# A change to a kernel

A Trainium2 kernel in raw Bass. Each change is traced through the code before it is run; then its result is given, and at the end why.

## The inputs

The reference program's inputs, by name, type and shape:

~~~text
L0_attn_x: float32 [8, 1024, 512]
L0_attn_Wd_q_w: float32 [512, 256]
L0_attn_Wd_q_b: float32 [256]
L0_attn_Wu_q_w: float32 [256, 512]
L0_attn_Wu_q_b: float32 [512]
L0_attn_Wq_r_w: float32 [256, 512]
L0_attn_Wq_r_b: float32 [512]
L0_attn_Wk_r_w: float32 [512, 512]
L0_attn_Wk_r_b: float32 [512]
L0_attn_Wd_kv_w: float32 [512, 256]
L0_attn_Wd_kv_b: float32 [256]
L0_attn_Wu_k_w: float32 [256, 512]
L0_attn_Wu_k_b: float32 [512]
L0_attn_Wu_v_w: float32 [256, 512]
L0_attn_Wu_v_b: float32 [512]
L0_attn_Wo_w: float32 [512, 512]
L0_attn_Wo_b: float32 [512]
L0_ffn_W_r: float32 [512, 512]
L0_ffn_W_k: float32 [512, 512]
L0_ffn_W_v: float32 [512, 512]
L0_ffn_mu_r: float32 [512]
L0_ffn_mu_k: float32 [512]
~~~

## The kernel

This version passes the check below. Parts that the changes do not touch are left out, as marked.

~~~python
import itertools
from contextlib import ExitStack
import concourse.bass as bass
from concourse import mybir
F32 = mybir.dt.float32
F32R = mybir.dt.float32r
ALU = mybir.AluOpType
ACT = mybir.ActivationFunctionType
AX = mybir.AxisListType.X
B, S, D, H = 8, 1024, 512, 16
DL = 256
HD = D // H
P = 128
FC = D // P
LC = DL // P
HG = P // HD
NG = B * FC
CH = 512
TPC = CH // P
CPB = S // CH
TR = 2
KT = S // P
# ... lines 23 to 25 left out
def is_first(c):
    return type(c) is int and c == 0
def fold_block(nc, sem, t, w, att, drams, x_v, x_in, x_loaded, ln):
    (wdq_d, wdkv_d, wuq_d, wqr_d, wuk_d, wuv_d, wkr_d, bdq_d, bdkv_d, buq_d, bqr_d, buk_d, bkr_d, buv_d,
     cos_d, sin_d, ident_d) = drams
    with ExitStack() as ctx:
        def sb(name, shape, dt=F32):
            return ctx.enter_context(nc.sbuf_tensor(name, shape, dt))
# ... lines 34 to 110 left out
                    m = nc.tensor.transpose(ps_t[:, f % TR, s * P:(s + 1) * P], x[:, s, f * P:(f + 1) * P], t["ident"][:])
# ... lines 112 to 168 left out
        def _(dve):
            def low(i, dst, src, hi):
                dve.wait_ge(hi_done, i + 1)
                nc.vector.tensor_tensor(dst, src, hi, ALU.subtract).then_inc(lo_done, 1)
# ... lines 173 to 178 left out
                nc.vector.tensor_tensor(w["k_lo"][:, c, 0:HD], ps_a[(FC + c) % 2][:, 0:HD], w["k_hi"][:, c, 0:HD], ALU.subtract)
                dve.wait_ge(k_sum, c + 1)
                nc.vector.tensor_tensor(w["k_lo"][:, c, HD:D], k_full[:, c % 2, HD:D], w["k_hi"][:, c, HD:D],
                                        ALU.subtract).then_inc(lo_done, 1)
# ... lines 183 to 239 left out
R3 = 3
NQ = S // CH
QT = CH // P
ROWS = 3 * HD
MR = 4
HALF_TILES = HG * QT
KCS = S // CH
def tiles(half, first, last):
    return [(half, j, kc) for j in range(first, last) for kc in range(KCS)]
USE = tiles(0, 0, HALF_TILES) + tiles(1, 0, 1) + [(0, HALF_TILES, 0)] + tiles(1, 1, HALF_TILES) + [(1, HALF_TILES, 0)]
USES = len(USE)
STEPS = USES
ROWS_AT = [USE.index((half, HALF_TILES, 0)) for half in range(2)]
# ... lines 253 to 262 stand in the diff
        for qc in range(NQ):
            sp.dma_start(att["q"][r][part * HD:(part + 1) * HD, qc, :, :].bitcast(F32),
                         src[n, :, qc * CH:(qc + 1) * CH].rearrange("(a p) t -> p a t", p=HD)).then_inc(att["loaded"][r], 16)
    for part, src in enumerate((kh_d, kh_d, kl_d)):
# ... lines 267 to 269 left out
def max_product(nc, pe, att, banks, ident, m, r, loads, u):
    half, j, kc = USE[u]
    bank = banks[BANK[u]]
# ... lines 273 to 276 left out
        nc.tensor.transpose(bank[0:HALF_TILES, 0:P], att["row_max"][:, half, :], ident[:]).then_inc(att["m_scored"], 1)
# ... lines 278 to 281 left out
    nc.tensor.matmul(bank[:, :], att["q"][r][0:ROWS, half, h, q * P:(q + 1) * P],
                     att["k"][r][0:ROWS, h, kc * CH:(kc + 1) * CH], start=True, stop=True).then_inc(att["m_scored"], 1)
def max_reduce(nc, dve, att, banks, m, u):
    half, j, kc = USE[u]
    bank = banks[BANK[u]]
# ... lines 287 to 295 stand in the diff
    if j == HALF_TILES - 1 and kc == KCS - 1:
        dve.wait_ge(att["m_read"], m * USES + u + 1)
        nc.vector.reduce_max(row_max[:, half, :], part_max[:, half, :, :], AX).then_inc(att["m_rows"], 1)
def stack_max(sp, held, att, n, r, half):
# ... lines 300 to 306 stand in the diff
    NI = len(ITEMS)
    STORED = 2 * FC
    PLAIN = STORED - 2
    RING = 4
# ... lines 311 to 314 left out
    with ExitStack() as ctx:
        def sb(name, shape, dt=F32):
            return ctx.enter_context(nc.sbuf_tensor(name, shape, dt))
# ... lines 318 to 333 left out
        ps_p = [ctx.enter_context(nc.psum_tensor(f"ps_p{i}", [P, CH], F32)) for i in range(RING)]
# ... lines 335 to 348 left out
        stored = [sem(f"stored{i}") for i in range(RING)]
# ... lines 350 to 353 left out
        def _(sp):
            def body(i, last):
# ... lines 356 to 361 left out
                for par in range(CPB):
# ... lines 363 to 367 left out
                    cs = slice(par * CH, (par + 1) * CH)
# ... lines 369 to 404 left out
                    m = nc.tensor.transpose(ps_t[f % TR][:, s * P:(s + 1) * P], x_in[par][:, s, f * P:(f + 1) * P], t["ident"][:])
# ... lines 406 to 505 left out
        def _(pool):
# ... lines 507 to 511 left out
            def body(i, last):
                for par in range(CPB):
                    c = i * CPB + par
                    cs = slice(par * CH, (par + 1) * CH)
# ... lines 516 to 533 left out
        def _(dve):
# ... lines 535 to 558 left out
            def low(c, n):
                kind, g = ITEMS[n]
                bias = t["bq"] if kind == "q" else t["bk"]
                dve.wait_ge(hi_done, c * STORED + n + 1)
                nc.vector.scalar_tensor_tensor(st_lo[:, n % RING, :], ps_p[n % RING][:, :], bias[:, g:g + 1],
                                               st_hi[:, n % RING, :], ALU.add, ALU.subtract).then_inc(lo_done, 1)
# ... lines 565 to 626 left out
            body(0, False)
# ... lines 628 to 634 stand in the diff
    UT = KB * HG
    TILES = UNITS * UT
    SR = 3
    PR = 3
    ADDS = ROUNDS + 1
# ... lines 640 to 645 left out
    def is_last(n):
        return type(n) is int and n == NG - 1
    def place(e):
        return e + (e >= L_AT) + (e >= L_AT + ROUNDS * UT)
    def l_place(n, qc):
        return RUN if is_last(n) and qc == NQ - 1 else L_AT + (qc + 1) * HALF_RUN
    def taken(n, v):
        if is_first(n):
            return v + (v < L_AT)
        return n * RUN + v
# ... lines 656 to 663 stand in the diff
        pairs = sb("pairs", [P, ROUNDS, HG, CH])
        o_sb = sb("o_sb", [P, NQ, CH])
        l_sb = sb("l_sb", [P, NQ, CH])
        ps_s = [ctx.enter_context(nc.psum_tensor(f"ps_s{i}", [P, CH], F32)) for i in range(SR)]
# ... lines 668 to 672 left out
        pv_done = sem("pv_done")
        pair_done = sem("pair_done")
# ... lines 675 to 682 stand in the diff
                step(n // R3, n % R3, n)
        @block.sync
        def _(sp):
            def store_o(n, qc):
                sp.wait_ge(o_out, n * NQ + qc + 1)
                sp.sem_inc(held, 1)
                sp.dma_start(o_d[n, :, qc * CH:(qc + 1) * CH], o_sb[:, qc, :]).then_inc(o_stored[qc], 16)
            def store_l(n, qc):
# ... lines 691 to 706 stand in the diff
                if not is_last(n):
                    stack_max(sp, held, att, n + 1, (r + 1) % R3, 1)
            load_group(sp, att, scratch, 1, 1)
            for r in range(1, R3):
                sp.dma_start(ks[r][ROWS:ROWS + 1, :, :].bitcast(F32),
                             ks[0][ROWS:ROWS + 1, :, :].bitcast(F32)).then_inc(rows_set, 16)
# ... lines 713 to 720 stand in the diff
        SPREAD_FIRST = [[0] * (UT + 1) if u < 2 else [2, 1, 1, 2, 1, 1, 2, 1, 0] for u in range(UNITS)]
        SPREAD_FIRST[UNITS - 1][UT] = 1
# ... lines 723 to 725 left out
        def _(pe):
# ... lines 727 to 751 left out
            def sums(n, qc):
# ... lines 753 to 802 left out
        def _(act):
            def take_o(n, qc):
                act.wait_ge(pv_done, n * UNITS + (qc + 1) * ROUNDS)
                if not is_first(n):
                    act.wait_ge(o_stored[qc], 16 * n)
                nc.scalar.copy(o_sb[:, qc, :], ps_o[:, :]).then_inc(o_out, 1)
            def take_l(n, qc):
                v = l_place(n, qc)
                act.wait_ge(sum_done, (n * NQ + qc + 1) * SUMS)
# ... lines 812 to 817 stand in the diff
                        take_o(n, 0)
                    if u == ROUNDS + 2:
                        take_l(n, 0)
                    if u == 1 and not is_first(n):
                        take_o(n - 1, 1)
                    if u == 2 and not is_first(n):
                        take_l(n - 1, 1)
                    if u >= PR or not is_first(n):
# ... lines 826 to 831 stand in the diff
                                             ACT.Exp, scale=SCALE).then_inc(exped, 1)
                if is_last(n):
# ... lines 834 to 837 left out
        def _(pool):
            def step(i, r, n):
                for u in range(UNITS):
# ... lines 841 to 860 left out
                    if w == 3:
                        pool.wait_ge(pair_done, h * ADDS + 4)
                        nc.gpsimd.tensor_tensor(pairs[:, 3, :, :], pairs[:, 2, :, :], pairs[:, 3, :, :],
                                                ALU.add).then_inc(pair_done, 1)
            rounds(step)
# ... lines 866 to 921 stand in the diff
        ln_step = sem("mix_ln_step")
# ... lines 923 to 925 left out
        xT_done = sem("xT_done")
        half_set = sem("mix_half_set")
# ... lines 928 to 933 stand in the diff
        xr_done = sem("xr_done")
        xrh_done = sem("xrh_done")
        xrl_done = sem("xrl_done")
# ... lines 937 to 942 left out
        gate_done = sem("gate_done")
        v_done = sem("mix_v_done")
        gated = sem("gated")
# ... lines 946 to 962 stand in the diff
            with eng.Fori(1, last_i) as i:
                body(i, False)
# ... lines 965 to 998 stand in the diff
                    c = i * CPB + par
# ... lines 1000 to 1014 stand in the diff
# ... lines 1015 to 1035 left out
                        m = nc.tensor.transpose(ps_t[f][:, s * P:(s + 1) * P], xn[:, s, f * P:(f + 1) * P], t["ident"][:])
                    m.then_inc(transposed, 1)
            def body(i, last):
                for par in range(CPB):
                    c = i * CPB + par
                    more = not (last and par == CPB - 1)
# ... lines 1042 to 1047 stand in the diff
                        else:
                            pe.wait_ge(gated, (c - 1) * TPC + g + 1)
                        gs = slice(g * P, (g + 1) * P)
# ... lines 1051 to 1056 stand in the diff
                    if more:
                        transposes(c + 1)
                    pe.wait_ge(kal_done, c * FC + FC)
                    for s in range(TPC):
                        pe.wait_ge(gate_done, c * TPC + s + 1)
                        by_token(s, ka_hi, ka_lo, "v").then_inc(v_done, 1)
# ... lines 1063 to 1075 stand in the diff
                    act.wait_ge(wo_done, c * TPC)
                nc.scalar.copy(o_hi[:], o_in[:]).then_inc(oh_done, 1)
            def x_T(c, par, batch):
                for f in range(FC):
                    act.wait_ge(transposed, c * FC + f + 1)
                    if f == 0 and (type(c) is not int or c >= 2):
# ... lines 1082 to 1088 stand in the diff
                    act.wait_ge(k_done, c * FC)
                nc.scalar.copy(xk_hi[:], mixed[:]).then_inc(xkh_done, 1)
                act.wait_ge(xr_done, c + 1)
                if not is_first(c):
                    act.wait_ge(r_done, c * TPC)
                nc.scalar.copy(xr_hi[:], diff[:]).then_inc(xrh_done, 1)
            def body(i, last):
                for par in range(CPB):
# ... lines 1097 to 1103 left out
                    for g in range(FC):
                        act.wait_ge(k_done, c * FC + g + 1)
                        if g >= RELU or not is_first(c):
                            act.wait_ge(kal_done, c * FC + g + 1 - RELU)
                        nc.scalar.activation(relu[:, g % RELU, :], ps_p[g][:, :], ACT.Relu).then_inc(relu_done, 1)
                        if g >= 1:
                            square_hi(g - 1)
                    square_hi(FC - 1)
# ... lines 1112 to 1131 stand in the diff
        def _(pool):
            nc.gpsimd.memset(xT[0][:, :, 0:1], 0.0).then_inc(zero_done, 1)
            nc.gpsimd.memset(minus_half[:], -0.5).then_inc(half_set, 1)
            pool.wait_ge(half_set, 1)
            pool.wait_ge(small_loaded, 16 * 3)
            def inv_std(c):
                pool.wait_ge(ln_step, c * 3 + 3)
                nc.gpsimd.tensor_tensor(rstd[:, :], rstd[:, :], minus_half[:, :], ALU.pow).then_inc(rstd_done, 1)
# ... lines 1140 to 1146 stand in the diff
            def add_bias(c, par, s):
                if s == 0:
                    pool.wait_ge(x_loaded, 16 * (c + 1))
                nc.gpsimd.tensor_tensor(xs[par][:, s, :], x_in[:, s, :], bo[:, :], ALU.add).then_inc(xb_done, 1)
# ... lines 1151 to 1156 left out
            def body(i, last):
                for par in range(CPB):
# ... lines 1159 to 1171 left out
                    if two_more:
                        o_low(c + 2)
                    if more:
# ... lines 1175 to 1190 stand in the diff
        @block.vector
        def _(dve):
# ... lines 1193 to 1199 stand in the diff
                    dve.wait_ge(xb_done, c * TPC + s + 1)
                    dve.wait_ge(wo_done, c * TPC + s + 1)
                    nc.vector.tensor_tensor(x[:, s, :], ps_p[s][:, :], x[:, s, :], ALU.add).then_inc(x1_done, 1)
# ... lines 1203 to 1220 left out
            def shift(c, par, batch, free_bank=lambda s: None):
                dve.wait_ge(xT_done, c * FC + FC)
                if par == 0:
                    dve.wait_ge(zero_done, 1)
                else:
                    dve.wait_ge(edge_done, batch + 1)
                cur, prev = xT[par][:, :, 1:CH + 1], xT[par][:, :, 0:CH]
                nc.vector.tensor_tensor(diff[:], cur, prev, ALU.subtract).then_inc(diff_done, 1)
                dve.wait_ge(diff_done, c + 1)
                for f in range(FC):
                    v = nc.vector.scalar_tensor_tensor(mixed[:, f, :], diff[:, f, :], mu_k[:, f:f + 1], prev[:, f, :],
                                                       ALU.mult, ALU.add)
                    if f == 1:
                        free_bank(0)
                v.then_inc(xk_done, 1)
                for f in range(FC):
                    if f in (0, 2):
                        free_bank(1 + f // 2)
                    v = nc.vector.scalar_tensor_tensor(diff[:, f, :], diff[:, f, :], mu_r[:, f:f + 1], prev[:, f, :],
# ... lines 1240 to 1245 stand in the diff
                dve.wait_ge(xrh_done, c + 1)
                nc.vector.tensor_tensor(xr_lo[:], diff[:], xr_hi[:], ALU.subtract).then_inc(xrl_done, 1)
            def body(i, last):
                for par in range(CPB):
                    c = i * CPB + par
                    more = not (last and par == CPB - 1)
                    def square_lo(g):
                        dve.wait_ge(kah_done, c * FC + g + 1)
                        nc.vector.tensor_tensor(ka_lo[:, g, :], relu[:, g % RELU, :], ka_hi[:, g, :],
                                                ALU.subtract).then_inc(kal_done, 1)
                    if more:
                        norm(c + 1, 1 - par)
                    for g in range(FC):
# ... lines 1259 to 1287 stand in the diff
    def scratch(name, shape, dt):
        return nc.dram_tensor(name, shape, dt, kind="Internal").ap()
    qk = [scratch(n, (B, FC, P, S), F32) for n in ("q_hi_scratch", "q_lo_scratch", "k_hi_scratch", "k_lo_scratch")]
    v_s = scratch("v_scratch", (B, FC, P, KT, P), F32)
# ... lines 1292 to 1312 stand in the diff
            "m_read": sem("m_read"),
# ... lines 1314 to 1320 stand in the diff
                return early.enter_context(nc.sbuf_tensor(name, shape, dt))
            t["cos"] = sb("cos", [2 * HD, S])
            t["sin"] = sb("sin", [2 * HD, S])
# ... lines 1324 to 1326 left out
            t["bv"] = sb("bv", [P, D])
            w = {k: sb("w_" + k, [P, FC, P if k == "rot" else D], F32R)
# ... lines 1329 to 1335 stand in the diff
                "rstd": sb("ln_rstd", [P, TPC]), "minus_half": sb("ln_minus_half", [P, TPC]),
                "turned": early.enter_context(nc.psum_tensor("ps_turned", [P, TR, CH], F32)),
                **{k: sem(k) for k in ("ln_step", "rstd_done", "normed", "transposed", "xhi_done", "xlo_done", "half_set")},
            }
# ... lines 1340 to 1348 stand in the diff
    from concourse.bass_utils import run_bass_kernel_spmd
# ... lines 1350 to 1382 left out
~~~

## The check

Each version is built for the chip and then run in the instruction-level simulator with its race detector on. The run must end, and the outputs must be finite and agree with the reference within bounds. A version can fail by a data race, a semaphore race, a deadlock, NaN or inf, wrong values, a read of memory that it has not written, or a refusal by the build. The simulator fills memory that was never written with NaN and refuses most reads of bytes that still belong to an earlier tile.

## Change 1, to the kernel above

~~~diff
--- before.py
+++ after.py
@@ -253,10 +253,56 @@
 BANK = [(sum(j < HALF_TILES for _, j, _ in USE[:u]) + (USE[u][1] == HALF_TILES)) % MR for u in range(USES)]
 EARLIER = [max(v for v in range(-USES, u) if BANK[v] == BANK[u]) for u in range(USES)]
 LOADS = 3 * NQ + 3
-def group_buffers(att, sb, r):
-    att["q"].append(sb(f"q_stack{r}", [ROWS + 1, NQ, HG, CH], F32R))
-    att["k"].append(sb(f"k_stack{r}", [ROWS + 1, HG, S], F32R))
-    att["v"].append(sb(f"v_tiles{r}", [P, KT, P]))
+def slot_buffers(sb, r):
+    return (sb(f"q_stack{r}", [P, 2, FC, D], F32R), sb(f"k_stack{r}", [P, 2, FC, D], F32R), sb(f"v_tiles{r}", [P, KT, P]))
+def group_views(att, slot):
+    q, k, v = slot
+    att["q"].append(q[0:ROWS + 1, :, :, :])
+    att["k"].append(k[0:ROWS + 1, :, :, :].rearrange("p n f d -> p (n f d)").rearrange("p (a t) -> p a t", a=HG))
+    att["v"].append(v)
+SC = H * S // P
+def mix_buffers0(sb):
+    return {"o_hi": sb("o_hi", [P, FC, CH], F32R), "o_lo": sb("o_lo", [P, FC, CH], F32R),
+            "w_o_lo": sb("mix_w_o_lo", [P, FC, D], F32R), "x_in": sb("mix_x_in", [P, TPC, D]),
+            "bo": sb("bo", [P, D]), "gate3": sb("gate3", [P, D])}
+def mix_buffers2(sb):
+    return {**{f"w_{k}": sb(f"mix_w_{k}", [P, FC, D], F32R) for k in ("o_hi", "k_lo", "r_lo", "k_hi")},
+            "relu": sb("relu", [P, 2, CH])}
+def raw_weights0(sb):
+    return [sb(f"raw_skip{i}", [P, FC, D]) for i in range(2)] + [sb("raw_o", [P, FC, D])]
+def raw_weights2(sb):
+    return [sb("early_inverse", [P, B - 1, SC]), sb("raw_skip2", [P, FC * D - (B - 1) * SC])] + [sb(f"raw_{k}", [P, FC, D]) for k in "kr"]
+def mix_start(buffers, raw, inverse, own, sem):
+    return {
+        **{k: buffers[k][:] for k in ("o_hi", "o_lo", "x_in", "bo", "gate3", "relu")},
+        "o_in": own("o_in", [P, FC, CH]),
+        "w_hi": {k: buffers[f"w_{k}_hi"][:] for k in "ok"},
+        "w_lo": {k: buffers[f"w_{k}_lo"][:] for k in "okr"},
+        "w_raw": {k: a[:] for k, a in zip("okr", raw)},
+        "sums": buffers["relu"][:].rearrange("p r t -> p (r t)")[:, 0:(B - 1) * SC].rearrange("p (b c) -> p b c", b=B - 1),
+        "inverse": inverse[:],
+        "mu_r": own("mu_r", [P, FC]), "mu_k": own("mu_k", [P, FC]),
+        "w_loaded": {k: sem(f"w_loaded_{k}") for k in "okrv"},
+        "small_loaded": sem("small_loaded"),
+        "x_loaded": sem("mix_x_loaded"), "o_loaded": sem("o_loaded"), "inv_loaded": sem("inv_loaded"),
+        "o_div": sem("o_div"), "oh_done": sem("oh_done"), "ol_done": sem("ol_done"),
+        "w_split_hi": sem("w_split_hi"), "w_split_lo": sem("w_split_lo"),
+        "l_loaded": sem("l_loaded"), "inv_done": sem("inv_done"), "inv_stored": sem("inv_stored"),
+        "o_stored": [sem(f"o_stored{q}") for q in range(NQ)],
+        "l_stored": [sem(f"l_stored{q}") for q in range(NQ)],
+    }
+def by_batch(a):
+    return a.rearrange("(b h) t -> b (h t)", b=B).rearrange("b (p c) -> p b c", p=P)
+def load_inverse(sp, mix, inv_d, dst, b, par):
+    cs = slice(par * CH, (par + 1) * CH)
+    inv_v = inv_d.rearrange("(b g a) t -> b g a t", g=FC, a=HG)
+    for a in range(HG):
+        sp.dma_start(dst[a * HD:(a + 1) * HD, :, :].bitcast(F32),
+                     inv_v[b, :, a, cs].rearrange("(o g) t -> o g t", o=1).broadcast_to([HD, FC, CH])
+                     ).then_inc(mix["inv_loaded"], 16)
+def load_heads(sp, mix, o_d, b, par):
+    o_v = o_d.rearrange("(b g) p t -> b p g t", g=FC)
+    sp.dma_start(mix["o_in"][:], o_v[b, :, :, par * CH:(par + 1) * CH]).then_inc(mix["o_loaded"], 16)
 def load_group(sp, att, scratch, n, r):
     qh_d, ql_d, kh_d, kl_d, v_d = scratch
     for part, src in enumerate((qh_d, ql_d, qh_d)):
@@ -287,9 +333,9 @@
     part_max, row_max, neg_max = att["part_max"], att["row_max"], att["neg_max"]
     dve.wait_ge(att["m_scored"], m * USES + u + 1)
     if j == HALF_TILES:
-        if not is_first(m):
-            dve.wait_ge(att["m_stacked"][half], 16 * m)
-        nc.vector.tensor_scalar(neg_max[:, half, :], bank[0:HALF_TILES, 0:P], -1.0, None,
+        if half == 1 or not is_first(m):
+            dve.wait_ge(att["m_stacked"][1 - half], 16 * (m + half))
+        nc.vector.tensor_scalar(neg_max[:, :], bank[0:HALF_TILES, 0:P], -1.0, None,
                                 ALU.mult).then_inc(att["m_read"], 1)
         return
     nc.vector.reduce_max(part_max[:, half, j, kc:kc + 1], bank[:, :], AX).then_inc(att["m_read"], 1)
@@ -300,7 +346,7 @@
     sp.wait_ge(att["m_read"], n * USES + ROWS_AT[half] + 1)
     sp.sem_inc(held, 1)
     sp.dma_start(att["q"][r][ROWS:ROWS + 1, half, :, :].bitcast(F32).rearrange("o a t -> o (a t)"),
-                 att["neg_max"][:, half, :].bitcast(F32)).then_inc(att["m_stacked"][half], 16)
+                 att["neg_max"][:, :].bitcast(F32)).then_inc(att["m_stacked"][half], 16)
 def project_block(nc, sem, held, t, w, x_v, x_in, x_loaded, ln, att, grouped, scratch):
     qh_d, ql_d, kh_d, kl_d, v_d = scratch
     ITEMS = [("q", 1), ("q", 2), ("q", 3), ("k", 1), ("k", 2), ("k", 3), ("q", 0), ("k", 0)] + [("v", s) for s in range(TPC)]
@@ -628,7 +674,7 @@
             with dve.Fori(1, last_i) as i:
                 body(i, False)
             body(last_i, True)
-def attend_block(nc, sem, held, t, att, scratch, o_d, l_d):
+def attend_block(nc, sem, held, t, att, scratch, o_d, l_s, inv_d, slot2, mix, x_v, wo_d, wr_d, wk_d, bo_d, mur_d, muk_d):
     KB = 2
     ROUNDS = KT // KB
     UNITS = NQ * ROUNDS
@@ -656,8 +702,9 @@
     with ExitStack() as ctx:
         def sb(name, shape, dt=F32):
             return ctx.enter_context(nc.sbuf_tensor(name, shape, dt))
-        for r in range(1, R3):
-            group_buffers(att, sb, r)
+        l_d = l_s.rearrange("(n a) t -> n a t", a=HG)
+        group_views(att, slot_buffers(sb, 1))
+        group_views(att, slot2)
         qs, ks, vt, ones = att["q"], att["k"], att["v"], att["ones"]
         loaded, v_loaded, m_scored, m_read, m_stacked = (att[k] for k in ("loaded", "v_loaded", "m_scored", "m_read", "m_stacked"))
         probs = sb("probs", [P, PR, KB, HG, CH])
@@ -675,8 +722,7 @@
         joined = sem("joined")
         sum_done = sem("sum_done")
         o_out = sem("o_out")
-        o_stored = [sem(f"o_stored{q}") for q in range(NQ)]
-        l_stored = [sem(f"l_stored{q}") for q in range(NQ)]
+        o_stored, l_stored = mix["o_stored"], mix["l_stored"]
         block = ctx.enter_context(nc.Block())
         def rounds(step):
             for n in range(NG):
@@ -691,16 +737,43 @@
                 sp.wait_ge(exped, taken(n, l_place(n, qc)))
                 sp.sem_inc(held, 1)
                 sp.dma_start(l_d[n, :, qc * CH:(qc + 1) * CH], l_sb[0:P - HD + 1:HD, qc, :]).then_inc(l_stored[qc], 16)
+            def load_weight(k, src):
+                sp.dma_start(mix["w_raw"][k], src.rearrange("(c p) n -> p c n", p=P)).then_inc(mix["w_loaded"][k], 16)
+            def weights_of_the_mix():
+                for q in range(NQ):
+                    sp.wait_ge(l_stored[q], 16 * FC * (B - 1))
+                sp.dma_start(mix["sums"], by_batch(l_s)[:, 0:B - 1, :]).then_inc(mix["l_loaded"], 16)
+                for k, src in (("k", wk_d), ("r", wr_d)):
+                    load_weight(k, src)
+                sp.dma_start(mix["mu_r"][:], mur_d).then_inc(mix["small_loaded"], 16)
+                sp.dma_start(mix["mu_k"][:], muk_d).then_inc(mix["small_loaded"], 16)
+            def first_chunk_of_the_mix():
+                load_weight("o", wo_d)
+                for q in range(NQ):
+                    sp.wait_ge(o_stored[q], 16 * FC)
+                load_heads(sp, mix, o_d, 0, 0)
+                sp.dma_start(mix["bo"], bo_d.rearrange("(a n) -> a n", a=1).broadcast_to([P, D])).then_inc(mix["small_loaded"], 16)
+                sp.dma_start(mix["x_in"], x_v[0, 0]).then_inc(mix["x_loaded"], 16)
+            def first_inverse_of_the_mix():
+                sp.wait_ge(mix["inv_done"], 1)
+                sp.dma_start(by_batch(inv_d)[:, 0:B - 1, :], mix["inverse"]).then_inc(mix["inv_stored"], 16)
+                sp.wait_ge(mix["inv_stored"], 16)
+                load_inverse(sp, mix, inv_d, mix["o_lo"], 0, 0)
             def step(i, r, n):
-                if not (type(n) is int and n + 2 >= NG):
-                    if not is_first(n):
-                        sp.wait_ge(pv_done, n * UNITS)
-                        sp.sem_inc(held, 1)
+                if not is_first(n):
+                    sp.wait_ge(pv_done, n * UNITS)
+                if n + 2 < NG:
                     load_group(sp, att, scratch, n + 2, (r + 2) % R3)
+                elif n + 2 == NG:
+                    weights_of_the_mix()
+                else:
+                    first_chunk_of_the_mix()
                 if not is_first(n):
                     store_o(n - 1, 1)
                     store_l(n - 1, 1)
-                if not is_last(n):
+                if is_last(n):
+                    first_inverse_of_the_mix()
+                else:
                     stack_max(sp, held, att, n + 1, (r + 1) % R3, 0)
                 store_o(n, 0)
                 store_l(n, 0)
@@ -713,8 +786,6 @@
             rounds(step)
             store_o(NG - 1, 1)
             store_l(NG - 1, 1)
-            for s in o_stored + l_stored:
-                sp.wait_ge(s, 16 * NG)
         SPREAD = [[1] * UT + [0] for _ in range(UNITS)]
         SPREAD[ROUNDS][2] = 2
         SPREAD[UNITS - 1][UT] = 1
@@ -812,6 +883,9 @@
                 if not is_first(n):
                     act.wait_ge(l_stored[qc], 16 * n)
                 nc.scalar.copy(l_sb[:, qc, :], ps_s[v % SR][:, :]).then_inc(exped, 1)
+            def weight_high(k):
+                act.wait_ge(mix["w_loaded"][k], 16)
+                nc.scalar.copy(mix["w_hi"][k], mix["w_raw"][k]).then_inc(mix["w_split_hi"], 1)
             def step(i, r, n):
                 for u in range(UNITS):
                     if u == ROUNDS + 1:
@@ -826,6 +900,14 @@
                         act.wait_ge(pv_done, n * UNITS + u - PR + 1)
                         qc, w = divmod(u - PR, ROUNDS)
                         act.wait_ge(pair_done, (n * NQ + qc) * ADDS + w + 1)
+                    if is_last(n) and u == ROUNDS - 1:
+                        act.wait_ge(mix["inv_stored"], 16)
+                        weight_high("o")
+                    if is_last(n) and u == ROUNDS:
+                        weight_high("k")
+                    if is_last(n) and u == UNITS - 1:
+                        act.wait_ge(mix["o_div"], 1)
+                        nc.scalar.copy(mix["o_hi"], mix["o_in"][:]).then_inc(mix["oh_done"], 1)
                     for x in range(UT):
                         act.wait_ge(scored, n * TILES + u * UT + x + 1)
                         nc.scalar.activation(probs[:, (r * UNITS + u) % PR, x // HG, x % HG, :], ps_s[place(u * UT + x) % SR][:, :],
@@ -866,56 +948,57 @@
         @block.vector
         def _(dve):
             def step(i, r, n):
+                def weight_low(k, split):
+                    dve.wait_ge(mix["w_split_hi"], split)
+                    nc.vector.tensor_tensor(mix["w_lo"][k], mix["w_raw"][k], mix["w_hi"][k], ALU.subtract).then_inc(mix["w_split_lo"], 1)
                 if not is_last(n):
                     for u in range(USES):
                         max_reduce(nc, dve, att, ps_m, n + 1, u)
+                    return
+                dve.wait_ge(mix["l_loaded"], 16)
+                nc.vector.reciprocal(mix["inverse"], mix["sums"]).then_inc(mix["inv_done"], 1)
+                dve.wait_ge(mix["o_loaded"], 16)
+                dve.wait_ge(mix["inv_loaded"], 16 * HG)
+                nc.vector.tensor_tensor(mix["o_in"][:], mix["o_in"][:], mix["o_lo"].bitcast(F32), ALU.mult).then_inc(mix["o_div"], 1)
+                weight_low("o", 1)
+                weight_low("k", 2)
+                dve.wait_ge(mix["oh_done"], 1)
+                nc.vector.tensor_tensor(mix["o_lo"], mix["o_in"][:], mix["o_hi"], ALU.subtract).then_inc(mix["ol_done"], 1)
             rounds(step)
-def mix_block(nc, sem, held, t, x_d, o_d, l_d, inv_d, wo_d, wr_d, wk_d, wv_d, bo_d, mur_d, muk_d, out_d):
+def mix_block(nc, sem, held, t, mix, x_v, o_d, l_d, inv_d, wv_d, out_d):
     RELU = 2
     with ExitStack() as ctx:
         def sb(name, shape, dt=F32):
             return ctx.enter_context(nc.sbuf_tensor(name, shape, dt))
-        w_hi = {k: sb(f"mix_w_{k}_hi", [P, FC, D], F32R) for k in "okrv"}
-        w_lo = {k: sb(f"mix_w_{k}_lo", [P, FC, D], F32R) for k in "okrv"}
-        bo = sb("bo", [P, D])
-        mu_r = sb("mu_r", [P, FC])
-        mu_k = sb("mu_k", [P, FC])
-        x_in = sb("mix_x_in", [P, TPC, D])
+        w_hi = {**mix["w_hi"], **{k: sb(f"mix_w_{k}_hi", [P, FC, D], F32R)[:] for k in "rv"}}
+        w_lo = {**mix["w_lo"], "v": sb("mix_w_v_lo", [P, FC, D], F32R)[:]}
+        bo, mu_r, mu_k, x_in = mix["bo"], mix["mu_r"], mix["mu_k"], mix["x_in"]
         xs = [sb(f"xs{i}", [P, TPC, D]) for i in range(2)]
-        o_in = sb("o_in", [P, FC, CH])
-        o_hi = sb("o_hi", [P, FC, CH], F32R)
-        o_lo = sb("o_lo", [P, FC, CH], F32R)
+        o_in, o_hi, o_lo = mix["o_in"], mix["o_hi"], mix["o_lo"]
         xT = [sb(f"xT{i}", [P, FC, CH + 1]) for i in range(2)]
         diff = sb("diff", [P, FC, CH])
         mixed = sb("mixed", [P, FC, CH])
-        xn = mixed[:].rearrange("p f t -> p (f t)").rearrange("p (s d) -> p s d", s=TPC)
+        relu = mix["relu"]
+        w_raw = {**mix["w_raw"], "v": diff[:]}
+        xn = mixed
         xk_hi = sb("xk_hi", [P, FC, CH], F32R)
         xk_lo = sb("xk_lo", [P, FC, CH], F32R)
         xr_hi = sb("xr_hi", [P, FC, CH], F32R)
         xr_lo = sb("xr_lo", [P, FC, CH], F32R)
-        relu = sb("relu", [P, RELU, CH])
         ka_hi = sb("ka_hi", [P, FC, CH], F32R)
         ka_lo = sb("ka_lo", [P, FC, CH], F32R)
-        gate = sb("gate", [P, TPC, D])
+        gate_most = sb("gate", [P, TPC - 1, D])
+        gate = [gate_most[:, s, :] for s in range(TPC - 1)] + [mix["gate3"]]
         stats = sb("mix_stats", [P, TPC, 6])
         mv = sb("mix_mv", [P, TPC, 2])
         rstd = sb("mix_rstd", [P, TPC])
         minus_half = sb("mix_minus_half", [P, TPC])
         ps_t = [ctx.enter_context(nc.psum_tensor(f"mix_t{i}", [P, CH], F32)) for i in range(FC)]
         ps_p = [ctx.enter_context(nc.psum_tensor(f"mix_p{i}", [P, CH], F32)) for i in range(TPC)]
-        w_loaded = {k: sem(f"w_loaded_{k}") for k in "okrv"}
-        small_loaded = sem("small_loaded")
-        w_split_hi = sem("w_split_hi")
-        w_split_lo = sem("w_split_lo")
-        l_loaded = sem("l_loaded")
-        inv_done = sem("inv_done")
-        inv_stored = sem("inv_stored")
-        x_loaded = sem("mix_x_loaded")
-        o_loaded = sem("mix_o_loaded")
-        inv_loaded = sem("inv_loaded")
-        o_div = sem("o_div")
-        oh_done = sem("oh_done")
-        ol_done = sem("ol_done")
+        w_loaded, small_loaded, w_split_hi, w_split_lo = (mix[k] for k in ("w_loaded", "small_loaded", "w_split_hi", "w_split_lo"))
+        l_loaded, inv_done, inv_stored = (mix[k] for k in ("l_loaded", "inv_done", "inv_stored"))
+        x_loaded, o_loaded, inv_loaded = (mix[k] for k in ("x_loaded", "o_loaded", "inv_loaded"))
+        o_div, oh_done, ol_done = (mix[k] for k in ("o_div", "oh_done", "ol_done"))
         xb_done = sem("xb_done")
         wo_done = sem("wo_done")
         x1_done = sem("x1_done")
@@ -928,6 +1011,10 @@
         zero_done = sem("zero_done")
         edge_done = sem("edge_done")
         diff_done = sem("diff_done")
+        first_diff = sem("first_diff")
+        first_mixed = sem("first_mixed")
+        first_hi = sem("first_hi")
+        first_lo = sem("first_lo")
         xk_done = sem("xk_done")
         xkh_done = sem("xkh_done")
         xkl_done = sem("xkl_done")
@@ -946,17 +1033,11 @@
         out_done = sem("out_done")
         out_stored = sem("out_stored")
         block = ctx.enter_context(nc.Block())
-        x_v = x_d.rearrange("b (h s p) d -> b h p s d", h=CPB, p=P)
         out_v = out_d.rearrange("b (h s p) d -> b h p s d", h=CPB, p=P)
-        o_v = o_d.rearrange("(b g) p t -> b p g t", g=FC)
         ORDER = "okrv"
-        staging = {"o": x_in, "k": xs[1], "r": diff, "v": mixed}
-        SC = H * S // P
-        sums = gate[:].rearrange("p s d -> p (s d)")[:, 0:B * SC].rearrange("p (b c) -> p b c", b=B)
-        inv = relu[:].rearrange("p r t -> p (r t)")[:, 0:B * SC].rearrange("p (b c) -> p b c", b=B)
-        def by_batch(a):
-            return a.rearrange("(b h) t -> b (h t)", b=B).rearrange("b (p c) -> p b c", p=P)
-        inv_v = inv_d.rearrange("(b g a) t -> b g a t", g=FC, a=HG)
+        sums, inv = (gate[s][:, 0:SC].rearrange("p (b c) -> p b c", b=1) for s in range(2))
+        first_inverse = ka_lo
+        first_mix = xT[1][:, :, 1:CH + 1]
         last_i = B - 1
         def chunks(eng, body):
             body(0, False)
@@ -965,34 +1046,16 @@
             body(last_i, True)
         @block.sync
         def _(sp):
-            def load_o(b, par, o_too=True):
-                cs = slice(par * CH, (par + 1) * CH)
-                if o_too:
-                    sp.dma_start(o_in[:], o_v[b, :, :, cs]).then_inc(o_loaded, 16)
-                for a in range(HG):
-                    sp.dma_start(o_lo[a * HD:(a + 1) * HD, :, :].bitcast(F32),
-                                 inv_v[b, :, a, cs].rearrange("(o g) t -> o g t", o=1).broadcast_to([HD, FC, CH])
-                                 ).then_inc(inv_loaded, 16)
-            sp.dma_start(sums, by_batch(l_d)).then_inc(l_loaded, 16)
-            sp.dma_start(o_in[:], o_v[0, :, :, 0:CH]).then_inc(o_loaded, 16)
-            sp.wait_ge(inv_done, 1)
-            sp.dma_start(by_batch(inv_d)[:, 0:1, :], inv[:, 0:1, :]).then_inc(inv_stored, 16)
-            for k, src in zip(ORDER, (wo_d, wk_d, wr_d, wv_d)):
-                sp.dma_start(staging[k][:], src.rearrange("(c p) n -> p c n", p=P)).then_inc(w_loaded[k], 16)
-                if k == "o":
-                    sp.wait_ge(inv_stored, 16)
-                    load_o(0, 0, o_too=False)
-                    sp.dma_start(bo[:], bo_d.rearrange("(a n) -> a n", a=1).broadcast_to([P, D])).then_inc(small_loaded, 16)
-                    sp.dma_start(mu_r[:], mur_d).then_inc(small_loaded, 16)
-                    sp.dma_start(mu_k[:], muk_d).then_inc(small_loaded, 16)
-                    sp.wait_ge(w_split_lo, 1)
-                    sp.dma_start(x_in[:], x_v[0, 0]).then_inc(x_loaded, 16)
-            sp.wait_ge(wo_done, TPC)
-            load_o(0, 1)
+            load_heads(sp, mix, o_d, 0, 1)
+            load_inverse(sp, mix, inv_d, first_inverse, 0, 1)
+            sp.dma_start(diff[:], wv_d.rearrange("(c p) n -> p c n", p=P)).then_inc(w_loaded["v"], 16)
+            for stored in mix["l_stored"] + mix["o_stored"]:
+                sp.wait_ge(stored, 16 * NG)
+            sp.dma_start(sums, by_batch(l_d)[:, B - 1:B, :]).then_inc(l_loaded, 16)
             sp.wait_ge(xb_done, TPC)
             sp.dma_start(x_in[:], x_v[0, 1]).then_inc(x_loaded, 16)
             sp.wait_ge(inv_done, 2)
-            sp.dma_start(by_batch(inv_d)[:, 1:B, :], inv[:, 1:B, :]).then_inc(inv_stored, 16)
+            sp.dma_start(by_batch(inv_d)[:, B - 1:B, :], inv).then_inc(inv_stored, 16)
             sp.wait_ge(inv_stored, 32)
             def body(i, last):
                 for par in range(CPB):
@@ -1000,15 +1063,17 @@
                     if not last:
                         sp.wait_ge(wo_done, c * TPC + 2 * TPC)
                         sp.sem_inc(held, 1)
-                        load_o(i + 1, par)
+                        load_heads(sp, mix, o_d, i + 1, par)
+                        load_inverse(sp, mix, inv_d, o_lo, i + 1, par)
                         sp.wait_ge(xb_done, c * TPC + 2 * TPC)
                         sp.sem_inc(held, 1)
                         sp.dma_start(x_in[:], x_v[i + 1, par]).then_inc(x_loaded, 16)
                     sp.wait_ge(out_done, c * TPC + TPC)
                     sp.sem_inc(held, 1)
-                    sp.dma_start(out_v[i, par], gate[:]).then_inc(out_stored, 16)
+                    sp.dma_start(out_v[i, par, :, 0:TPC - 1, :], gate_most[:]).then_inc(out_stored, 16)
+                    sp.dma_start(out_v[i, par, :, TPC - 1, :], gate[TPC - 1]).then_inc(out_stored, 16)
             chunks(sp, body)
-            sp.wait_ge(out_stored, 16 * B * CPB)
+            sp.wait_ge(out_stored, 32 * B * CPB)
         @block.tensor
         def _(pe):
             def product(out, stat_hi, stat_lo, mov_hi, mov_lo):
@@ -1042,6 +1107,8 @@
                     if more:
                         project(c + 1)
                     pe.wait_ge(xkl_done, c + 1)
+                    if is_first(c):
+                        pe.wait_ge(w_split_lo, 2)
                     for g in range(FC):
                         if more:
                             pe.wait_ge(x1_done, (c + 1) * TPC + g + 1)
@@ -1051,6 +1118,8 @@
                         product(ps_p[g][:, :], lambda f: w_hi["k"][:, f, gs], lambda f: w_lo["k"][:, f, gs],
                                 lambda f: xk_hi[:, f, :], lambda f: xk_lo[:, f, :]).then_inc(k_done, 1)
                     pe.wait_ge(xrl_done, c + 1)
+                    if is_first(c):
+                        pe.wait_ge(w_split_lo, len(ORDER))
                     for s in range(TPC):
                         pe.wait_ge(relu_done, c * TPC + s + 1)
                         by_token(s, xr_hi, xr_lo, "r").then_inc(r_done, 1)
@@ -1063,13 +1132,12 @@
             pe.wait_ge(w_split_lo, 1)
             project(0)
             transposes(0)
-            pe.wait_ge(w_split_lo, len(ORDER))
             chunks(pe, body)
         @block.scalar
         def _(act):
             def weights_high(k):
                 act.wait_ge(w_loaded[k], 16)
-                nc.scalar.copy(w_hi[k][:], staging[k][:]).then_inc(w_split_hi, 1)
+                nc.scalar.copy(w_hi[k], w_raw[k]).then_inc(w_split_hi, 1)
             def o_high(c):
                 act.wait_ge(o_div, c + 1)
                 if not is_first(c):
@@ -1082,7 +1150,15 @@
                         act.wait_ge(xr_done, c - 1)
                         if par == 0:
                             act.wait_ge(edge_done, batch)
+                    elif f == 0 and c == 1:
+                        act.wait_ge(xkl_done, 1)
                     nc.scalar.copy(xT[par][:, f, 1:CH + 1], ps_t[f][:, :]).then_inc(xT_done, 1)
+            def first_highs():
+                for f in range(FC):
+                    act.wait_ge(*((xk_done, 1) if f == FC - 1 else (first_mixed, f + 1)))
+                    nc.scalar.copy(xk_hi[:, f, :], first_mix[:, f, :]).then_inc(xkh_done if f == FC - 1 else first_hi, 1)
+                act.wait_ge(xr_done, 1)
+                nc.scalar.copy(xr_hi[:], diff[:]).then_inc(xrh_done, 1)
             def highs(c):
                 act.wait_ge(xk_done, c + 1)
                 if not is_first(c):
@@ -1112,20 +1188,18 @@
                     for s in range(TPC):
                         act.wait_ge(r_done, c * TPC + s + 1)
                         if s == 0 and not is_first(c):
-                            act.wait_ge(out_stored, 16 * c)
-                        nc.scalar.activation(gate[:, s, :], ps_p[s][:, :], ACT.Sigmoid).then_inc(gate_done, 1)
+                            act.wait_ge(out_stored, 32 * c)
+                        nc.scalar.activation(gate[s], ps_p[s][:, :], ACT.Sigmoid).then_inc(gate_done, 1)
                     if more:
                         x_T(c + 1, 1 - par, i + par)
                         if not (last and par == CPB - 2):
                             o_high(c + 2)
                         highs(c + 1)
-            weights_high("o")
-            o_high(0)
-            for k in ORDER[1:]:
+            for k in ORDER[2:]:
                 weights_high(k)
+            o_high(1)
             x_T(0, 0, 0)
-            o_high(1)
-            highs(0)
+            first_highs()
             act.wait_ge(inv_stored, 32)
             chunks(act, body)
         @block.gpsimd
@@ -1140,7 +1214,8 @@
             def divide(c):
                 pool.wait_ge(o_loaded, 16 * (c + 1))
                 pool.wait_ge(inv_loaded, 16 * HG * (c + 1))
-                nc.gpsimd.tensor_tensor(o_in[:], o_in[:], o_lo[:].bitcast(F32), ALU.mult).then_inc(o_div, 1)
+                inverse = first_inverse[:] if type(c) is int and c == 1 else o_lo
+                nc.gpsimd.tensor_tensor(o_in[:], o_in[:], inverse.bitcast(F32), ALU.mult).then_inc(o_div, 1)
             def o_low(c):
                 pool.wait_ge(oh_done, c + 1)
                 nc.gpsimd.tensor_tensor(o_lo[:], o_in[:], o_hi[:], ALU.subtract).then_inc(ol_done, 1)
@@ -1175,16 +1250,16 @@
                         pool.wait_ge(xr_done, c + 2)
                     for s in range(TPC):
                         pool.wait_ge(gated, c * TPC + s + 1)
-                        nc.gpsimd.tensor_tensor(gate[:, s, :], gate[:, s, :], xs[par][:, s, :], ALU.add).then_inc(out_done, 1)
+                        nc.gpsimd.tensor_tensor(gate[s], gate[s], xs[par][:, s, :], ALU.add).then_inc(out_done, 1)
                         if two_more:
                             pool.wait_ge(out_done, c * TPC + s + 1)
                             add_bias(c + 2, par, s)
             for s in range(TPC):
                 add_bias(0, 0, s)
+            divide(1)
             inv_std(0)
+            o_low(1)
             edge(0)
-            divide(1)
-            o_low(1)
             for s in range(TPC):
                 add_bias(1, 1, s)
             chunks(pool, body)
@@ -1193,7 +1268,7 @@
             def weights_low(n):
                 k = ORDER[n]
                 dve.wait_ge(w_split_hi, n + 1)
-                nc.vector.tensor_tensor(w_lo[k][:], staging[k][:], w_hi[k][:], ALU.subtract).then_inc(w_split_lo, 1)
+                nc.vector.tensor_tensor(w_lo[k], w_raw[k], w_hi[k], ALU.subtract).then_inc(w_split_lo, 1)
             def norm(c, par):
                 x = xs[par]
                 for s in range(TPC):
@@ -1240,6 +1315,29 @@
                                                        ALU.mult, ALU.add)
                 v.then_inc(xr_done, 1)
                 free_bank(3)
+            def first_shift():
+                def low(f):
+                    dve.wait_ge(*((xkh_done, 1) if f == FC - 1 else (first_hi, f + 1)))
+                    nc.vector.tensor_tensor(xk_lo[:, f, :], first_mix[:, f, :], xk_hi[:, f, :],
+                                            ALU.subtract).then_inc(xkl_done if f == FC - 1 else first_lo, 1)
+                dve.wait_ge(zero_done, 1)
+                for f in range(FC):
+                    dve.wait_ge(xT_done, f + 1)
+                    cur, prev = xT[0][:, f, 1:CH + 1], xT[0][:, f, 0:CH]
+                    nc.vector.tensor_tensor(diff[:, f, :], cur, prev, ALU.subtract).then_inc(diff_done if f == FC - 1 else first_diff, 1)
+                    dve.wait_ge(*((diff_done, 1) if f == FC - 1 else (first_diff, f + 1)))
+                    nc.vector.scalar_tensor_tensor(first_mix[:, f, :], diff[:, f, :], mu_k[:, f:f + 1], prev,
+                                                   ALU.mult, ALU.add).then_inc(xk_done if f == FC - 1 else first_mixed, 1)
+                    if f >= 1:
+                        low(f - 1)
+                low(FC - 1)
+                for f in range(FC):
+                    v = nc.vector.scalar_tensor_tensor(diff[:, f, :], diff[:, f, :], mu_r[:, f:f + 1], xT[0][:, f, 0:CH],
+                                                       ALU.mult, ALU.add)
+                v.then_inc(xr_done, 1)
+            def first_shift_low():
+                dve.wait_ge(xrh_done, 1)
+                nc.vector.tensor_tensor(xr_lo[:], diff[:], xr_hi[:], ALU.subtract).then_inc(xrl_done, 1)
             def shift_low(c):
                 dve.wait_ge(xkh_done, c + 1)
                 nc.vector.tensor_tensor(xk_lo[:], mixed[:], xk_hi[:], ALU.subtract).then_inc(xkl_done, 1)
@@ -1259,29 +1357,21 @@
                         square_lo(g)
                     def gated_value(s):
                         dve.wait_ge(v_done, c * TPC + s + 1)
-                        nc.vector.tensor_tensor(gate[:, s, :], ps_p[s][:, :], gate[:, s, :], ALU.mult).then_inc(gated, 1)
+                        nc.vector.tensor_tensor(gate[s], ps_p[s][:, :], gate[s], ALU.mult).then_inc(gated, 1)
                     if more:
                         shift(c + 1, 1 - par, i if par == 0 else i + 1, gated_value)
                         shift_low(c + 1)
                     else:
                         for s in range(TPC):
                             gated_value(s)
-            dve.wait_ge(l_loaded, 16)
-            nc.vector.reciprocal(inv[:, 0:1, :], sums[:, 0:1, :]).then_inc(inv_done, 1)
-            weights_low(0)
-            dve.wait_ge(o_loaded, 16)
-            dve.wait_ge(inv_loaded, 16 * HG)
-            nc.vector.tensor_tensor(o_in[:], o_in[:], o_lo[:].bitcast(F32), ALU.mult).then_inc(o_div, 1)
-            dve.wait_ge(oh_done, 1)
-            nc.vector.tensor_tensor(o_lo[:], o_in[:], o_hi[:], ALU.subtract).then_inc(ol_done, 1)
+            weights_low(2)
+            dve.wait_ge(l_loaded, 32)
+            nc.vector.reciprocal(inv, sums).then_inc(inv_done, 1)
             dve.wait_ge(small_loaded, 16 * 3)
-            dve.sem_inc(held, 1)
-            for n in range(1, len(ORDER)):
-                weights_low(n)
             norm(0, 0)
-            nc.vector.reciprocal(inv[:, 1:B, :], sums[:, 1:B, :]).then_inc(inv_done, 1)
-            shift(0, 0, 0)
-            shift_low(0)
+            weights_low(3)
+            first_shift()
+            first_shift_low()
             chunks(dve, body)
 def block_program(nc, x, wdqT, bdq, wuq, buq, wqr, bqr, wkr, bkr, wdkvT, bdkv, wuk, buk, wuv, buv, wo, bo,
                   wrT, wkT, wvT, mu_r, mu_k, cos, sin, ident, out):
@@ -1292,21 +1382,27 @@
     o_s = scratch("o_scratch", (NG, P, S), F32)
     l_s = scratch("l_scratch", (NG * HG, S), F32)
     inv_s = scratch("inv_scratch", (NG * HG, S), F32)
+    x_v = x.rearrange("b (h s p) d -> b h p s d", h=CPB, p=P)
     with ExitStack() as ctx:
         def sem(name):
             return ctx.enter_context(nc.semaphore(name))
         held = sem("held")
-        t = {"ident": ctx.enter_context(nc.sbuf_tensor("ident", [P, P], F32))}
-        kept = ExitStack()
-        def keep(name, shape, dt=F32):
-            return kept.enter_context(nc.sbuf_tensor(name, shape, dt))
+        def lasting(name, shape, dt=F32):
+            return ctx.enter_context(nc.sbuf_tensor(name, shape, dt))
+        t = {"ident": lasting("ident", [P, P])}
+        def overlaid(buffers, *which):
+            with ExitStack() as passing:
+                return buffers(lambda name, shape, dt=F32: passing.enter_context(nc.sbuf_tensor(name, shape, dt)), *which)
+        slot0 = overlaid(slot_buffers, 0)
+        raw0 = overlaid(raw_weights0)
+        mix0 = mix_buffers0(lasting)
         att = {
             "q": [], "k": [], "v": [],
-            "ones": keep("ones", [P, HD]),
+            "ones": lasting("ones", [P, HD]),
             "ones_done": sem("ones_done"),
-            "part_max": keep("part_max", [P, 2, HG * QT, KCS]),
-            "row_max": keep("row_max", [P, 2, HG * QT]),
-            "neg_max": keep("neg_max", [HG * QT, 2, P], F32R),
+            "part_max": lasting("part_max", [P, 2, HG * QT, KCS]),
+            "row_max": lasting("row_max", [P, 2, HG * QT]),
+            "neg_max": lasting("neg_max", [HG * QT, P], F32R),
             "loaded": [sem(f"stack_loaded{r}") for r in range(R3)],
             "v_loaded": [sem(f"vt_loaded{r}") for r in range(R3)],
             "m_scored": sem("m_scored"),
@@ -1314,7 +1410,7 @@
             "m_rows": sem("m_rows"),
             "m_stacked": [sem(f"m_stacked{h}") for h in range(2)],
         }
-        group_buffers(att, keep, 0)
+        group_views(att, slot0)
         grouped = [d.rearrange("b g p t -> (b g) p t") for d in qk] + [v_s.rearrange("b g p k d -> (b g) p k d")]
         with ExitStack() as early:
             def sb(name, shape, dt=F32):
@@ -1329,7 +1425,6 @@
                  for k in ("q_hi", "q_lo", "k_hi", "k_lo", "v_hi", "v_lo", "rot")}
             x_in = [sb(f"x_in{i}", [P, TPC, D]) for i in range(CPB)]
             x_loaded = [sem(f"x_loaded{i}") for i in range(CPB)]
-            x_v = x.rearrange("b (h s p) d -> b h p s d", h=CPB, p=P)
             ln = {
                 "xT_hi": [sb("xT_hi0", [P, FC, CH], F32R)], "xT_lo": [sb("xT_lo0", [P, FC, CH], F32R)],
                 "stats": sb("ln_stats", [P, TPC, 6]), "mv": sb("ln_mv", [P, TPC, 2]),
@@ -1340,9 +1435,12 @@
             fold_block(nc, sem, t, w, att, (wdqT, wdkvT, wuq, wqr, wuk, wuv, wkr, bdq, bdkv, buq, bqr, buk, bkr, buv,
                                        cos, sin, ident), x_v, x_in, x_loaded, ln)
             project_block(nc, sem, held, t, w, x_v, x_in, x_loaded, ln, att, grouped, (*qk, v_s))
-        attend_block(nc, sem, held, t, att, grouped, o_s, l_s.rearrange("(n a) t -> n a t", a=HG))
-        kept.close()
-        mix_block(nc, sem, held, t, x, o_s, l_s, inv_s, wo, wrT, wkT, wvT, bo, mu_r, mu_k, out)
+        slot2 = overlaid(slot_buffers, 2)
+        raw2 = overlaid(raw_weights2)
+        mix = mix_start({**mix0, **mix_buffers2(lasting)}, raw0[2:] + raw2[2:], raw2[0], lasting, sem)
+        attend_block(nc, sem, held, t, att, grouped, o_s, l_s, inv_s, slot2, mix, x_v,
+                     wo, wrT, wkT, bo, mu_r, mu_k)
+        mix_block(nc, sem, held, t, mix, x_v, o_s, l_s, inv_s, wvT, out)
 def kernel(**inputs):
     import numpy as np
     import concourse.bacc as bacc
~~~

### Trace

1. The diff, hunk by hunk.
 - Slot and start helpers: `slot_buffers`, `group_views`, `mix_buffers0/2`, `raw_weights0/2`, `mix_start`, `load_inverse` and `load_heads` are new.
 - `max_reduce`/`stack_max`: `neg_max` loses its half axis, and the wait moves to `m_stacked[1 - half]`.
 - Attend setup: slot 1 is local, slot 2 is an overlay, and `o_stored`/`l_stored` come from `mix`.
 - Attend SP: mix loads at n = 30 and 31; the closing waits on `o_stored + l_stored` are removed.
 - Attend ACT/DVE: o and k weight splits, early reciprocal, first division.
 - Mix allocations: `gate` is split into `gate_most` and `gate3`; `first_inverse = ka_lo`; `first_mix` lies in `xT[1]`.
 - Mix SP, PE, ACT, Pool, DVE: new start order, `first_highs`, `first_shift`, `out_stored` by 32.
 - `block_program`: overlays and `lasting` buffers.

2. Overlays. A slot is 16384 + 16384 + 4096 = 36864 B. mix0 is 4*8192 + 2*2048 = 36864 and mix2 is 4*8192 + 4096 = 36864. `raw_o` is at 16384 of slot 0, exactly on `w_o_lo`. In slot 2, `early_inverse` (3584) plus `raw_skip2` (4608) make 8192, so `raw_k` lies on `w_k_lo` and `raw_r` on `w_r_lo`. The low subtraction is then elementwise in place, after `w_split_hi`. `sums` (896 elements) fits `relu` (1024).

3. Are the slots free when the mix data lands? Group 29 uses slot 2, 30 slot 0, 31 slot 1. SP at n = 30 waits `pv_done` 30*UNITS (group 29 finished), then writes slot 2. At n = 31 it waits 31*UNITS and writes slot 0. ACT writes `w_hi["o"]` over `early_inverse` only after `inv_stored` 16. These close.

4. `neg_max`. Half 0 of m waits `m_stacked[1]` at 16*m; half 1 waits `m_stacked[0]` at 16*(m+1). For m = 1 these are 16 and 32. SP stacks half 0 before half 1 in each step, so neither wait needs a later DMA. Group 0's calls are left out.

5. Does the last attend step deadlock? SP needs `o_out` and `exped` from `take_o(30,1)` and `take_l(30,1)`, at ACT u = 1 and 2. ACT waits for `inv_stored` only at u = ROUNDS-1 = 3. `inv_done` needs `l_loaded`, issued at n = 30 after `l_stored` reached 16*28, whose last store was issued at step 28. ACT's `o_div` wait at u = 7 needs only DVE and loads already issued. No cycle.

6. DRAM ranges: the early sum read covers batches 0 to 6 while stores go to batch 7; `load_heads` reads groups 0 to 3 after `o_stored` 64. Disjoint or ordered.

7. Space in bytes, attend: ident 512, ones 128, part_max 256, row_max 128, neg_max 512, mix0 and mix2 73728, `o_in` 8192, mu 32, total 83488. Slot 1 takes it to 120352, `probs` (49152) to 169504, `pairs` (32768) to 202272, `o_sb` to 206368, `l_sb` to 210464. The Trainium skill's SBUF page leaves about 208 KiB = 212992. It fits.
 Mix, from 83488: w_hi r, v and w_lo v to 108064; xs to 124448; two `xT` of 8208 to 140864; diff and mixed to 157248; xk and xr to 190016; ka_hi to 198208; ka_lo to 206400; gate_most to 212544; the small ones to 212704. It fits; a few 32-byte roundings still leave room.

8. Start of mix. Pool does `divide(1)`, then `inv_std(0)`, then `o_low(1)`. ACT's `o_high(1)` needs `o_div` 2 and `wo_done` 4, from `project(0)` with `w_split_lo` 1 already met. DVE needs w_split_hi 3, then l_loaded 32, then `norm(0, 0)`, whose `rstd` comes after `divide(1)`. No cycle.
 `first_shift` and `first_highs`: first_mixed 1..3 then xk_done 1, answered by first_hi 1..3 then xkh_done 1, with `low(f - 1)` one step behind. Closes. `first_mix` is overwritten by `x_T(1)` only after `xkl_done` 1. The edge column 0 is outside 1:CH+1.
 wv staging in `diff` is read by ACT (w_split_hi 4) and DVE before `first_shift` writes it.
 `gate` waits 32*c for the two stores per chunk. `sums` and `inv` in gate rows 0 and 1 are guarded by ACT's `inv_stored` 32.

9. The removed waits. Attend ended with `sp.wait_ge(s, 16 * NG)` for every `o_stored` and `l_stored`. They held back the end of attend until the last stores had read `o_sb` and `l_sb`. Now attend's SP ends with `store_o(NG - 1, 1)` and `store_l(NG - 1, 1)`, still in flight. Both buffers belong to attend's `ExitStack`, so mix reuses their bytes.
 Which mix access first touches 202272 to 210464? By step 7 `ka_lo` is 198208 to 206400 and covers all of `o_sb`; `gate_most` covers nearly all of `l_sb`.

10. Is that first access ordered after the stores? Mix SP runs `load_heads(sp, mix, o_d, 0, 1)`, then `load_inverse(sp, mix, inv_d, first_inverse, 0, 1)`, which writes all of `ka_lo`. The loop `for stored in mix["l_stored"] + mix["o_stored"]: sp.wait_ge(stored, 16 * NG)` comes after. For `o_stored[1]` nothing earlier waits for 512: ACT's last wait, in `take_o(31, 1)`, is 16*31 = 496. A join of the engines at the block's end orders instructions, not the reads of a store that is outstanding on SP's queue; no printed line waits for them.
 `o_sb[:, 1, :]` is 204320 to 206368, inside rows f = 2 and 3 of `ka_lo`. The store reads it while the HD-row loads write it. Both are on SP's queue, but the Trainium skill's DMA page says nothing orders DMAs across the 16 engines and that the completion semaphore is the ordering available; same-queue placement is no substitute. The load also splits over 32 partitions and the store over 128, so the same bytes can be handled by different engines.

11. Could the `sums` load into gate row 0 race with `l_sb` too? It is issued after the waits for 512, so it closes. DVE's write of `inv` in gate row 1 comes after `l_loaded` 32, from that same load; the other ACT and DVE writes of `ka_lo` and `gate` come later through `inv_stored` 32. The unguarded access is the inverse load alone.

12. Weighing: slots, `neg_max`, the new semaphores and space close. What remains is the write of `ka_lo` over `o_sb`, with the final output store's completion wait moved behind it. It rests on the stack layout added up in step 7 and on the race detector not taking same-queue DMAs as ordered. The forecast is a data race between the last `store_o` and the first `load_inverse` of the mix.

Verdict before the run: it fails with a data race (chance of passing: 27 in 100).

### Result

The version failed with a data race.

~~~text
RaceCondition: Single-core race (core 0)
WRITE(ka_lo) without proper synchronization with prior op READ(o_sb) that updates o_stored0 to 512, but this WRITE only waited on o_stored0 >= 496. Both are SDMA packets (numbered per (queue, engine) ring, over the whole run, in the order their producers registered them): prior is packets on HWDGE queue of SP (qSPDynamicHW) engines 0,1,2,3,4,5,6,7,8,9,10,11,12,13,14,15 (#877 on engine 0); current is packets on HWDGE queue of SP (qSPDynamicHW) engines 0,1,2,3,4,5,6,7,8,9,10,11,12,13,14,15 (#882 on engine 0): the two DMAs spray these bytes over their engines differently (or the simulator does no [cut]
Prior Instruction I-4079 :  SP DMACopy out=[dt.float32@o_scratch_set+4063232:[[1024, 128], [1, 512]]] in=[dt.float32@o_sb_set:[[1024, 128], [1, 512]]] queue=qSPDynamicHW mode=Copy oob_is_err=True cce_op=AluOpType.bypass single_packet=False ant_dge_precooked=True  update:S[o_stored0]+=16
Current Instruction I-25868 :  SP DMACopy out=[dt.float32@ka_lo_set:[[2048, 32], [512, 4], [1, 512]]] in=[dt.float32@inv_scratch_set+512:[[0, 32], [4096, 4], [1, 512]]] queue=qSPDynamicHW mode=Copy oob_is_err=True cce_op=AluOpType.bypass single_packet=False ant_dge_precooked=True  update:S[inv_loaded]+=16
~~~

## Trying a fix

Steps 9 and 10 found this fault. The message gives the `o_stored0` side: the `o_sb` read brings 512, while the `ka_lo` write waited only for 496. The same load covers both halves of `o_sb`, so the four completion waits must precede `load_inverse`.

~~~diff
--- before.py
+++ after.py
@@ -1048,8 +1048,8 @@
         def _(sp):
             load_heads(sp, mix, o_d, 0, 1)
+            for stored in mix["l_stored"] + mix["o_stored"]:
+                sp.wait_ge(stored, 16 * NG)
             load_inverse(sp, mix, inv_d, first_inverse, 0, 1)
             sp.dma_start(diff[:], wv_d.rearrange("(c p) n -> p c n", p=P)).then_inc(w_loaded["v"], 16)
-            for stored in mix["l_stored"] + mix["o_stored"]:
-                sp.wait_ge(stored, 16 * NG)
             sp.dma_start(sums, by_batch(l_d)[:, B - 1:B, :]).then_inc(l_loaded, 16)
             sp.wait_ge(xb_done, TPC)
~~~

All four store semaphores reach 512 before SP issues a write to `ka_lo`, so both halves of `o_sb` are free. The stores are already issued and need no mix instruction, so no wait cycle appears; counts and space stay unchanged. `load_heads` may stay ahead because `o_in` is a lasting buffer. Later `gate` accesses follow the same waits. The remaining risk is a second fault that the first one hid, likely around left-out lines. Chance of passing: 85 in 100.

The patched version failed with a data race.

~~~text
RaceCondition: Single-core race (core 0)
WRITE(diff) without proper synchronization with prior op READ(diff) which is DVE instruction #2771, but this WRITE is only synchronized with DVE instructions through #2770.
Prior Instruction I-28132 : DVE TensorTensor wait:S[w_split_hi]>=4 out=[dt.float32r@mix_w_v_lo_set:[[2048, 128], [1, 2048]]] in=[dt.float32@diff_set:[[2048, 128], [1, 2048]], dt.float32r@mix_w_v_hi_set:[[2048, 128], [1, 2048]]] op=AluOpType.subtract  update:S[w_split_lo]++1
Current Instruction I-28135 : DVE TensorTensor wait:S[xT_done]>=1 out=[dt.float32@diff_set:[[2048, 128], [1, 512]]] in=[dt.float32@xT0_set+1:[[2052, 128], [1, 512]], dt.float32@xT0_set:[[2052, 128], [1, 512]]] op=AluOpType.subtract  update:S[first_diff]++1
~~~

### A second try, on top of the first

The first fault is gone, and another one that it hid now shows. DVE instruction #2771 is `weights_low(3)`, which reads `diff` as the raw v weight and adds to `w_split_lo`. The current instruction is the first subtraction of `first_shift`, which writes `diff[:, 0, :]`. DVE is ordered only through #2770. Its `xT_done` wait counts an ACT copy that does not depend on #2771. The change set this off by moving that weight to `diff` and placing `weights_low(3)` directly before `first_shift()`. A repair must wait for completion of this DVE read. `w_split_lo` counts o and k in attend, then r and v here, so 4 covers it. One wait between the calls covers every slice. Later overwrites of `diff` follow `xkh_done` or `xrh_done`, whose ACT copies follow the earlier reads.

~~~diff
--- before.py
+++ after.py
@@ -1371,4 +1371,5 @@
             norm(0, 0)
             weights_low(3)
+            dve.wait_ge(w_split_lo, len(ORDER))
             first_shift()
             first_shift_low()
~~~

DVE reaches the first write of `diff` only after all four low splits finish, including the v read. The fourth increment belongs to the preceding DVE instruction, so the wait cannot form a cycle and adds no count or space. PE already waits for the same total. The inner `first_shift` dependencies have their own waits. The remaining risk is a further hidden race in the new startup order or in left-out lines. Chance of passing: 80 in 100.

The patched version passed the check.

The run confirms that both hunks together pass, and the first run shows that the moved waits alone do not; the added wait was not tried alone, and the patched version was not run on a chip. The patch cures the first fault and clears the second report; whether a chip would meet the second is not shown here. The first try's "the four completion waits must precede `load_inverse`" is too strict: the `o_stored` waits and `l_stored[0]` are for bytes under `ka_lo`, while `l_stored[1]` is needed only before the `sums` load. The second try's "Later overwrites of `diff` follow `xkh_done` or `xrh_done`" does not hold in `shift`: its first write of `diff` for chunk 1 follows the read in `first_shift_low` through `xrl_done`, PE's `r_done` and ACT's `xT_done`. The patch gives up the overlap of the v weight load with the last stores: that load could stay ahead, since `diff`, at 140864 to 149056, is clear of `o_sb` and `l_sb`. The first forecast put a second fault "likely around left-out lines"; both of its instructions are printed.

## Why change 1 failed

The rule is from the Trainium skill's DMA page: nothing orders DMAs across the engines, even from one queue, and the full completion count shows that a DMA is done. Within one ring, a later packet's write does come after an earlier packet's read, but the message says that these two DMAs spray the bytes over their engines differently. In the passing kernel attend's closing waits on every store semaphore supplied that order. A chip is exposed too: the store may read inverses in place of attention output.

The second fault has its own rule. The check does not take DVE program order as showing that the instruction just before has finished its reads, so an overwrite of the same bytes by the very next DVE instruction needs a wait that follows them. Not every pair on DVE is reported: `shift` reads `diff[:, f, :]` for `mixed` and later overwrites it in place, by an instruction that itself reads the same slice, with no wait on the first read between, and the check passes. Before the change the v weight was staged in `mixed` and read before `norm(0, 0)`, and `shift` began only after that and a reciprocal.

The trace in hindsight. The forecast of the first failure was right. Step 10 decided it: the removed wait, the 496 and the DMA ordering rule.

Step 12 forecast the race for the last `store_o`, which is `store_o(NG - 1, 1)`; the message names `o_stored0`, so the reported store is `store_o(31, 0)`. By step 10 that later store is unordered with the load too, but the message does not report it. Step 10 traced only `o_stored[1]`; `o_sb[:, 0, :]`, at 202272 to 204320, also lies in `ka_lo`.

Step 11 asked about `l_sb` but left out its first bytes, where by step 7 `ka_lo` also overlaps it. Its "The unguarded access is the inverse load alone" holds for the old store buffers, but not for mix as a whole.

Step 8 closed `diff` on queue order alone for the DVE read, with no wait quoted. The run after the first try refuted that, and the patched version adds the wait. Step 12 therefore closed the start of mix too early. The first result settles its doubt about same-queue DMAs: the detector does not take these as ordered.

To carry over. When a phase's closing waits for its stores move into the next phase, add up the new buffers' addresses and check that every write not ordered after the moved waits, by a DMA or by an engine, stays clear of the old stores' source bytes. When a staging buffer moves too, look for what orders its next write after its last read, also when the two are neighbouring instructions on one engine.
